# A change to a kernel

A Trainium2 kernel in raw Bass. Each change is traced through the code before it is run; then its result is given, and at the end why.

## The inputs

From the reference program:

~~~python
kernel_name = 'mk_lm_tower_d1_tok_ids1024_r4_3f8f19'
~~~

The reference program's inputs, by name, type and shape:

~~~text
x: int32 [32, 512]
L0_tok_tok_table: float32 [8000, 256]
L0_tok_pos_table: float32 [512, 256]
L0_tok_seg_table: float32 [2, 256]
L0_attn_wq: float32 [256, 256]
L0_attn_wk: float32 [256, 256]
L0_attn_wv: float32 [256, 256]
L0_attn_wgq: float32 [256, 128]
L0_attn_wgk: float32 [256, 128]
L0_attn_wgv: float32 [256, 128]
L0_attn_r_out_w: float32 [128, 256]
L0_attn_gate_local_w: float32 [16, 16]
L0_attn_gate_remote_w: float32 [16, 16]
L0_attn_w_out: float32 [256, 256]
L0_ffn_centroids: float32 [8, 256]
L0_ffn_ln_g: float32 [256]
L0_ffn_ln_b: float32 [256]
L0_ffn_w1: float32 [8, 256, 1024]
L0_ffn_b1: float32 [8, 1024]
L0_ffn_w2: float32 [8, 1024, 256]
L0_ffn_b2: float32 [8, 256]
~~~

## The kernel

This version passes the check below. Parts that the changes do not touch are left out, as marked.

~~~python
from contextlib import ExitStack
import numpy as np
import concourse.bass as bass
from concourse import mybir
from concourse.alu_op_type import AluOpType as ALU
F32 = mybir.dt.float32
BF16 = mybir.dt.bfloat16
I32 = mybir.dt.int32
U32 = mybir.dt.uint32
ACT = mybir.ActivationFunctionType
AX = mybir.AxisListType
P = 128
D = 256
KC = D // P
H = 16
HD = D // H
LH = 8
LD = LH * HD
NL = 64
W = 64
SEP = 102
EPS = 1e-5
NEG = -1e30
G = 4
NU = 5
BITS = 4
RADIX = 1 << BITS
DIGITS = 32 // BITS
TAKEN = -3e38
GT = 4
AHEAD = 3
HB = 4
OW = HD + 1
def packed(a):
    bits = (np.ascontiguousarray(a.reshape(P, -1), np.float32).view(np.uint32) >> 16).astype(np.uint16)
    return bits.view(np.float32)
def constants(S):
    i = np.arange(P)
    q = np.arange(W)
    tiles = S // P
    ident = np.eye(P, dtype=np.float32)
    parity = np.stack([(i // HD) % 2 == 0, (i // HD) % 2 == 1], 1).astype(np.float32)
    unit = np.stack([i % 32 == HD, i % 32 == 0], 1)
    before = i[:, None] < i[None, :]
    lane = np.broadcast_to(i[None, :], (P, P))
    f = lambda a: np.ascontiguousarray(a.reshape(P, -1).astype(np.float32))
    rows = 32 * np.arange(2)[None, :] + (i % 32)[:, None]
    onehot = rows[:, :, None] == q[None, None, :]
    r = rows[:, :, None]
    none = np.full((P, 2, W), NEG)
    prev_q, diag_q = np.where(q <= r, NEG, 0.0), np.where(q > r, NEG, 0.0)
# ... lines 52 to 54 left out
    odd_key = np.stack([np.concatenate([none, diag_k], 2), np.concatenate([prev_k, diag_k], 2)], 1)
    step = S // NL
    half, tile, lat = np.arange(2), np.arange(tiles), np.arange(NL)
    tok = P * tile[None, None, None, :] + W * half[None, :, None, None] + rows[:, None, :, None]
    lat_query = np.where(lat > tok[..., None] // step, NEG, 0.0)
    lat_key = np.where(r > np.arange(S) // step, NEG, 0.0)
    cols = [f(ident), f(parity * HD ** -0.5), f(parity), f(parity * (NL / S)), f(unit), f(before), f(lane), f(i),
            packed(onehot), packed(by_query), packed(even_key), packed(odd_key), packed(lat_query), packed(lat_key)]
    digit = np.arange(1, RADIX, dtype=np.int64)[None, :] << (32 - BITS * (1 + np.arange(DIGITS, dtype=np.int64)))[:, None]
    digits = np.broadcast_to(digit.astype(np.uint32).view(np.int32).reshape(1, -1), (P, DIGITS * (RADIX - 1)))
    return np.concatenate(cols, 1), [c.shape[1] for c in cols], np.ascontiguousarray(digits)
def tower(nc, ins, out, cin, din, widths, SEQS, S, V, F, E):
    TS = S // P
    TOK = SEQS * S
    NT = TOK // P
    C = TOK // E
    CT = C // P
    GR = CT // GT
    FC = F // P
    LC = min(8, NT // 8)
    LT = NT // LC
    assert S // NL * NL == S and TS == 4 and NT <= P and CT == GR * GT
    ctx = ExitStack()
    with ctx:
        attention = ExitStack()
        def sb(name, shape, dt=F32, stack=ctx):
            return stack.enter_context(nc.sbuf_tensor(name, shape, dt))
        def sba(name, shape, dt=F32):
            return sb(name, shape, dt, attention)
        def sem(name):
            return ctx.enter_context(nc.semaphore(name))
        h1_rows = nc.dram_tensor("h1_rows", [TOK, D], F32, kind="Internal").ap()
        h1_tiles = h1_rows.rearrange("(n p) d -> p n d", p=P)
        banks = ctx.enter_context(nc.psum_tensor("banks", [P, 4, 512], F32))
        S_ps, T_ps = [banks[:, j, :] for j in (0, 1)], [banks[:, j, :] for j in (2, 3)]
        O_ps = [ctx.enter_context(nc.psum_tensor(f"O_ps{j}", [P, 512], F32)) for j in range(2)]
        M_ps = [ctx.enter_context(nc.psum_tensor(f"M_ps{j}", [P, 512], F32)) for j in range(2)]
        cst = sb("cst", [P, sum(widths)])
        at = np.cumsum([0] + widths)
        (c_ident, c_query, c_parity, c_latent, c_unit, c_before, c_lane, c_part, onehot, by_query, even_key, odd_key,
         lat_query, lat_key) = (cst[:, int(at[n]):int(at[n + 1])] for n in range(len(widths)))
        onehot = onehot.bitcast(BF16).rearrange("p (r m) -> p r m", r=2)
        by_query = by_query.bitcast(BF16).rearrange("p (v r k) -> p v r k", v=2, r=2)
        even_key = even_key.bitcast(BF16).rearrange("p (r q) -> p r q", r=2)
        odd_key = odd_key.bitcast(BF16).rearrange("p (v r q) -> p v r q", v=2, r=2)
        lat_query = lat_query.bitcast(BF16).rearrange("p (a r t n) -> p a r t n", a=2, r=2, t=TS)
        lat_key = lat_key.bitcast(BF16).rearrange("p (r q) -> p r q", r=2)
        cen = sb("cen", [E, D])
        cenT = sb("cenT", [P, KC, E])
        ln_rows = sb("ln_rows", [2 * KC, P])
        ln = sb("ln", [P, 2 * KC])
        lnb_row = sb("lnb_row", [P, KC, P])
        kb = sb("kb", [P, E])
        idx_all = sb("idx_all", [P, TS, SEQS + AHEAD], I32)
        seg_all = sb("seg_all", [P, TS, SEQS + AHEAD])
# ... lines 110 to 112 left out
        mx = sb("mx", [P, 2, H])
        mxl = sb("mxl", [P, TS * LH])
        scr = sb("scr", [P, 1])
        rc = sb("rc", [P, H + LH])
        sg = sb("sg", [P, 2 * H])
        cl = sb("cl", [P, H])
# ... lines 119 to 168 left out
        wout = sba("wout", [P, KC, D + E])
        gates = sba("gates", [P, 2, D])
        gprod = sba("gprod", [P, KC, 2, D])
# ... lines 172 to 180 left out
        st0 = sba("st0", [P, 6])
# ... lines 182 to 257 left out
        s_setE = sem("s_setE")
# ... lines 259 to 263 left out
        s_xn = sem("s_xn")
# ... lines 265 to 274 left out
        s_O = sem("s_O")
# ... lines 276 to 282 left out
        def stand(eng):
            eng.sem_inc(s_stand, 1)
        TAKER = {"ET": "A", "RT": "A", "RO": "D", "MT": "A", "WO": "D", "MX": "A",
# ... lines 286 to 298 left out
        MAKE = ("ET", "Q", "K", "G", "PK", "PV", "V")
        TAIL = {"VAL": 6, "RT": 7, "RO": 7, "MT": 8, "WO": 8}
        EMBED_AT, IDX_AT, POOL_AT, NORM_AT = {5: 0, 6: 1, 7: 2, 8: 3}, 4, 2, {6: 0, 7: 1, 8: 2, 9: 3}
        def lag(task):
            name, t = task
            return (TAIL[name] + 2 * t) // len(plan) if name in TAIL else 0
        loop_tasks = [x for half in plan for x in half if x[0] != "VAL"]
        head_tasks = [x for x in loop_tasks if x[0] in MAKE]
        first_tasks = [x for x in loop_tasks if lag(x) == 0]
        ending_tasks = [x for x in loop_tasks if x[0] not in MAKE]
        last_tasks = [x for x in loop_tasks if lag(x) == 1]
        class Misc:
            def __init__(self, step, par=0):
                mine = lambda ts, e: sum(TAKER[x[0]] == e for x in ts)
                number = isinstance(step, int)
                if isinstance(step, str):
                    self.tasks, self.prev, known, more = head_tasks, [], [], 0
                elif number and step == 0:
                    self.tasks, self.prev, known, more = first_tasks, head_tasks, head_tasks, 0
                elif number and step == SEQS:
                    self.tasks, self.prev, known, more = last_tasks, ending_tasks, \
                        head_tasks + first_tasks + ending_tasks, SEQS - 2
                else:
                    self.tasks = ending_tasks if number and step == SEQS - 1 else loop_tasks
                    self.prev = first_tasks if number and step == 1 else loop_tasks
                    known, more = head_tasks + first_tasks, step - 1
                self.old = not (isinstance(step, str) or number and step == 0)
                self.new = self.tasks is not last_tasks
                self.make = self.tasks is not last_tasks and self.tasks is not ending_tasks
                self.n0 = more * len(loop_tasks) + len(known)
                if number and step == SEQS:
                    self.parity = self.n0 % 2
                else:
                    self.parity = (len(known) + (par + 1) * len(loop_tasks) * self.old) % 2
                self.before = {e: more * mine(loop_tasks, e) + mine(known, e) for e in "AD"}
            def here(self, task):
                return task in self.tasks
            def bank(self, task):
                return M_ps[(self.parity + self.tasks.index(task)) % 2]
            def done(self, task):
                if task in self.tasks:
                    return self.n0 + (self.tasks.index(task) + 1)
                return self.n0 - (len(self.prev) - self.prev.index(task) - 1)
            def free(self, eng, task):
                k = self.tasks.index(task) - 2
                if k >= 0:
                    e, count = TAKER[self.tasks[k][0]], self.out(self.tasks[k])
                elif self.prev:
                    e = TAKER[self.prev[k][0]]
                    count = self.before[e] - sum(TAKER[x[0]] == e for x in self.prev[len(self.prev) + k + 1:])
                else:
                    return
                eng.wait_ge(s_mA if e == "A" else s_mD, count)
            def out(self, task, reader=None):
                e = TAKER[task[0]]
                if task in self.tasks and (reader is None or self.tasks.index(task) < self.tasks.index(reader)):
                    k = self.tasks.index(task)
                    return self.before[e] + sum(TAKER[x[0]] == e for x in self.tasks[:k + 1])
                return self.out_before(task)
            def out_before(self, task):
                e = TAKER[task[0]]
                k = self.prev.index(task)
                return self.before[e] - sum(TAKER[x[0]] == e for x in self.prev[k + 1:])
            def end(self, e):
                return self.before[e] + sum(TAKER[x[0]] == e for x in self.tasks)
        LOADS = 20
        block = ctx.enter_context(nc.Block())
        @block.sync
        def _(sp):
            v1 = lambda a: a.rearrange("(c p) -> c p", p=P)
            v2 = lambda a: a.rearrange("(c p) n -> p c n", p=P)
            loads = [
                (xi[:, :], ins["x"]), (cst[:, :], cin), (digits[:, :, :].rearrange("p a b -> p (a b)"), din),
                (b1_rows[:, :], ins["b1"].rearrange("e (m p) -> (e m) p", p=P)),
                (segs[:, 0, :], ins["seg_table"][0:1, :].to_broadcast([P, D])),
                (segs[:, 1, :], ins["seg_table"][1:2, :].to_broadcast([P, D])),
                (P16[:, :, :], ins["pos_table"].rearrange("(t p) d -> p t d", p=P)),
                (wq[:, :, :], v2(ins["wq"])), (wk[:, :, :], v2(ins["wk"])),
                (wvg[:, :, 0:D], v2(ins["wv"])), (wgq[:, :, :], v2(ins["wgq"])),
                (wgk[:, :, :], v2(ins["wgk"])), (wgv[:, :, :], v2(ins["wgv"])),
                (wro[:, :], ins["r_out_w"]), (wout[:, :, 0:D], v2(ins["w_out"])),
                (gates[:, 0, :], ins["gate_local_w"].rearrange("(a h) d -> a (h d)", a=1).to_broadcast([P, D])),
                (gates[:, 1, :], ins["gate_remote_w"].rearrange("(a h) d -> a (h d)", a=1).to_broadcast([P, D])),
                (cen[:, :], ins["centroids"]),
                (ln_rows[0:KC, :], v1(ins["ln_g"])), (ln_rows[KC:2 * KC, :], v1(ins["ln_b"])),
# ... lines 384 to 387 left out
            def store(b, q):
                m = Misc(b, q % 2)
                for half in plan:
# ... lines 391 to 401 left out
                    for task in half:
                        name, t = task
                        if name == "WO" and m.here(task):
                            sp.wait_ge(s_mD, m.out(task))
                            sp.dma_start(h1_tiles[:, bass.ds(TS * (b - lag(task)) + t, 1), :],
                                         h1[:, t % 2, :].unsqueeze(1)).then_inc(s_h1out[t % 2], 16)
            store(0, 0)
            store(1, 1)
# ... lines 410 to 421 left out
            sp.dma_start(w2[:, :, :], w2_v[:, 0, :, :]).then_inc(s_w2, 16)
            sp.dma_start(b2[:, :], ins["b2"][0:1, :].to_broadcast([P, D])).then_inc(s_b2, 16)
            with sp.Fori(0, E - 1) as e:
                src1 = w1_v[:, bass.ds(e + 1, 1), :, :].rearrange("p a c f -> p (a c) f")
# ... lines 426 to 433 left out
        def pool_gather_rows(pool, n, t):
            if not (isinstance(n, int) and n == 0):
                pool.wait_ge(s_h0, TS * n + t - TS + 1)
            pool.wait_ge(s_idx, n + 1)
            stand(pool)
            nc.gpsimd.indirect_dma_start(
                rows[:, t, :], None, ins["tok_table"],
                bass.IndirectOffsetOnAxis(idx_now[:, t:t + 1], 0)).then_inc(s_rows[t], 16)
        def pool_norm(pool, n, t, hb, m):
            pool.wait_ge(s_var0, TS * n + t + 1)
            nc.gpsimd.tensor_tensor(out=rs0[:, t:t + 1], in0=ve0[:, t:t + 1], in1=mhalf[:, :],
                                    op=ALU.pow).then_inc(s_rs0, 1)
            pool.wait_ge(s_rs0, TS * n + t + 1)
            if m is not None:
                pool.wait_ge(s_misc, m.done(("ET", t)))
            stand(pool)
            nc.gpsimd.tensor_tensor(out=std0[:, hb, t:t + 1], in0=ve0[:, t:t + 1], in1=rs0[:, t:t + 1],
                                    op=ALU.mult).then_inc(s_std, 1)
            nc.gpsimd.tensor_scalar(xn[:, t, :], hres[:, hb, t, :], mv0[:, t, 0:1], rs0[:, t:t + 1],
                                    ALU.subtract, ALU.mult).then_inc(s_xn, 1)
        def pool_gather(pool, gi, q, idx, col):
            pool.wait_ge(s_fin, max(GT * gi, 1) if isinstance(gi, int) else GT * gi)
            stand(pool)
            half = (col // GT) % 2
            nc.gpsimd.indirect_dma_start(
                hrow[:, half, q, :], None, h1_rows,
                bass.IndirectOffsetOnAxis(idx[:, col:col + 1], 0)).then_inc(s_gr[q], 16)
# ... lines 461 to 494 left out
        def pool_power(pool, gi):
            pool.wait_ge(s_var2, gi + 1)
            nc.gpsimd.tensor_tensor(out=rs2[:, :, :], in0=ve2[:, :, :],
                                    in1=mhalf[:, :].unsqueeze(2).to_broadcast([P, 2, GT]), op=ALU.pow).then_inc(s_rs2, 1)
        @block.gpsimd
        def _(pool):
# ... lines 501 to 512 left out
            def sequence(b, q):
                m = Misc(b, q % 2)
                ahead = not isinstance(b, int) or b + 2 < SEQS
                for n, half in enumerate(plan):
                    if ahead and n in EMBED_AT:
                        pool_gather_rows(pool, b + 3, EMBED_AT[n])
                    if ahead and n in NORM_AT:
                        pool_norm(pool, b + 2, NORM_AT[n], (q + 2) % HB, m)
# ... lines 521 to 589 left out
        def act_exp(act, k, u, pair):
            act.wait_ge(s_ST, 2 * k + pair + 1)
            dst = latT if u == 0 else probT[(u - 1) % 2]
            nc.scalar.activation(dst[:, 2 * pair:2 * pair + 2, :], banks[:, 2 * pair:2 * pair + 2, :],
                                 ACT.Exp).then_inc(s_exp, 1)
        def act_rows(act, gi, q, half):
            if q == 0:
                act.wait_ge(s_scales, gi + 1)
            if q >= 2:
                act.wait_ge(s_yT, GT * gi + q - 1)
            nc.scalar.activation(y2[:, q % 2, :], hrow[:, half, q, :], ACT.Identity, scale=rs2[:, 0, q:q + 1],
                                 bias=nmr[:, 0, q:q + 1]).then_inc(s_y2, 1)
            nc.scalar.activation(hrow[:, half, q, :], hrow[:, half, q, :], ACT.Identity, scale=r1[:, q:q + 1],
                                 bias=nmr[:, 1, q:q + 1]).then_inc(s_scaled, 1)
        def act_group(act, gi, g):
            act_rows(act, gi, 0, g % 2)
            for q in range(GT):
                if q + 1 < GT:
                    act_rows(act, gi, q + 1, g % 2)
                act_transposed(act, gi, q, g)
        def act_transposed(act, gi, q, g):
            act.wait_ge(s_yT, GT * gi + q + 1)
            for c in range(KC):
                ins_ = nc.scalar.activation(hT[g % 2][:, c, q * P:(q + 1) * P], T_ps[q % 2][:, c * P:(c + 1) * P],
                                            ACT.Identity, scale=ln[:, c:c + 1], bias=ln[:, KC + c:KC + c + 1])
            ins_.then_inc(s_hT, 1)
        def act_expert(act, e, last):
            for g in range(GR):
                gi = GR * e + g
                if g == 0:
                    act.wait_ge(s_b1, e + 1)
                for m in range(FC):
                    act.wait_ge(s_l1, FC * gi + m + 1)
                    nc.scalar.activation(hid[:, m, :], S_ps[m % 2][:, 0:GT * P], ACT.Gelu_apprx_tanh,
                                         bias=b1[:, m:m + 1]).then_inc(s_hid, 1)
                if g + 1 < GR or not last:
                    act_group(act, gi + 1, g + 1 if g + 1 < GR else 0)
# ... lines 627 to 713 left out
        LPS = M_ps[1][:, 0:CT]
# ... lines 715 to 761 left out
        PE_PARTS = [("radix", k) for k in range(DIGITS)] + [("ties", 0), ("pos", 0)] + [("list", k) for k in range(LC)]
        DVE_PARTS = [(x, k) for k in range(DIGITS) for x in ("count", "digit")] + \
            [(x, 0) for x in ("cut", "ties", "pos", "places")] + [("list", k) for k in range(LC)] + [("numbers", 0)]
        def pe_rows(pe, gi, q):
            pe.wait_ge(s_y2, GT * gi + q + 1)
            if q >= 2:
                pe.wait_ge(s_hT, GT * gi + q - 1)
            else:
                pe.wait_ge(s_hid, 2)
            for c in range(KC):
                mm = nc.tensor.transpose(T_ps[q % 2][:, c * P:(c + 1) * P], y2[:, q % 2, c * P:(c + 1) * P], c_ident)
            mm.then_inc(s_yT, 1)
        def pe_expert(pe, e, last):
            for g in range(GR):
# ... lines 776 to 789 left out
                for q in range(GT):
# ... lines 791 to 793 left out
                    for m in range(FC):
                        if q == 0 and m >= FC - 2:
                            pe.wait_ge(s_hid, 2 + FC * gi + m + 1)
                        mm = nc.tensor.matmul(O_ps[q % 2][:, 0:D], hid[:, m, q * P:(q + 1) * P], w2[:, m, :],
                                              start=m == 0, stop=m == FC - 1)
                    mm.then_inc(s_l2, 1)
# ... lines 800 to 809 left out
        def _(pe):
            pe.wait_ge(s_load, 16 * LOADS)
            pe.wait_ge(s_init, 3)
            for t in range(TS):
                nc.tensor.transpose(M_ps[0][:, t * SEQS:(t + 1) * SEQS], xw[:, t * P:(t + 1) * P],
                                    c_ident[0:SEQS, 0:SEQS])
                nc.tensor.transpose(M_ps[0][:, (TS + t) * SEQS:(TS + t + 1) * SEQS], xs[:, t * P:(t + 1) * P],
                                    c_ident[0:SEQS, 0:SEQS])
            for c in range(KC):
                mm = nc.tensor.transpose(M_ps[1][:, c * E:(c + 1) * E], cen[:, c * P:(c + 1) * P], c_ident[0:E, 0:E])
            nc.tensor.transpose(M_ps[1][:, 128:128 + E * FC], b1_rows[:, :], c_ident[0:E * FC, 0:E * FC])
            mm = nc.tensor.transpose(M_ps[1][:, 32:32 + 2 * KC], ln_rows[:, :], c_ident[0:2 * KC, 0:2 * KC])
            mm.then_inc(s_setT, 1)
            pe.wait_ge(s_setE, 2)
            for c in range(KC):
                mm = nc.tensor.matmul(M_ps[1][:, 64:64 + E], lnb_row[:, c, :], cenT[:, c, :],
                                      start=c == 0, stop=c == KC - 1)
            mm.then_inc(s_setT, 1)
            pe.wait_ge(s_setE, 4)
            for c in range(KC):
                nc.tensor.matmul(O_ps[1][:, 0:E], lnb_row[:, c, :], cenT[:, c, :], start=c == 0, stop=c == KC - 1)
            for c in range(KC):
                for k in range(KC):
                    mm = nc.tensor.transpose(O_ps[0][:, (c * KC + k) * P:(c * KC + k + 1) * P],
                                             wout[:, k, c * P:(c + 1) * P], c_ident)
            mm.then_inc(s_setT, 1)
            pe.wait_ge(s_setE, 6)
            for k in range(KC):
                for c in range(KC):
                    mm = nc.tensor.matmul(O_ps[1][:, (1 + k) * E:(2 + k) * E], gprod[:, c, 0, k * P:(k + 1) * P],
                                          cenT[:, c, :], start=c == 0, stop=c == KC - 1)
            mm.then_inc(s_setT, 1)
            m = Misc("head")
            for task in head_tasks:
                pe_misc(pe, m, task, None)
            pe.wait_ge(s_setE, 8)
            strip = [slice(32 * g, 32 * (g + 1)) for g in range(G)]
            side = [slice(0, W), slice(W, P)]
            def top_scores(m, b, par, s):
                if s == 0:
                    pe.wait_ge(s_mA, m.out_before(("PK", 0)))
                elif s == 1:
                    pe.wait_ge(s_mA, m.out_before(("K", 1)))
                if not (isinstance(b, int) and NU * b + s < 2):
                    pe.wait_ge(s_exp, 2 * (NU * b + s - 1))
                t = s - 1
                for r in range(2):
                    for g in range(G):
                        for a in range(2):
                            if s == 0:
                                nc.tensor.matmul(banks[side[a], g, :].rearrange("p (j t n) -> p j t n", j=2, t=TS),
                                                 onehot[strip[g], r, :],
                                                 lat_query[strip[g], a, r, :, :].unsqueeze(1).to_broadcast([32, 2, TS, NL]),
                                                 start=r == 0, stop=False)
                            else:
                                nc.tensor.matmul(banks[side[a], g, :].rearrange("p (h k) -> p h k", h=G),
                                                 onehot[strip[g], r, :],
                                                 by_query[strip[g], min(t, 1) if a == 0 else 1, r, :].unsqueeze(1)
                                                 .to_broadcast([32, G, P]), start=r == 0, stop=False)
                for n in range(2 * TS if s == 0 else G):
                    j, c = divmod(n, TS if s == 0 else KC)
                    for g in range(G):
                        for a in range(2):
                            if s == 0:
                                at_ = c * P + a * W
                                mm = nc.tensor.matmul(banks[side[a], g, n * NL:(n + 1) * NL],
                                                      Gq[par][strip[g], j, at_:at_ + W], Gk[par][strip[g], j, :],
                                                      start=False, stop=n == 2 * TS - 1)
                            else:
                                at_ = t * P + a * W
                                mm = nc.tensor.matmul(banks[side[a], g, n * P:(n + 1) * P],
                                                      Qt[par][strip[g], j, c, at_:at_ + W],
                                                      Kt[par][strip[g], j, c, at_:at_ + P],
                                                      start=False, stop=n == G - 1)
                        if g % 2 and n == (2 * TS if s == 0 else G) - 1:
                            mm.then_inc(s_S, 1)
            def key_scores(b, par, u, drained):
                pe.wait_ge(s_max, drained)
                pe.wait_ge(s_low[u], 32 * b + 32)
                t = u - 1
                for r in range(2):
                    for g in range(G):
                        for a in range(2):
                            if u == 0:
                                nc.tensor.matmul(banks[side[a], g, :], onehot[strip[g], r, :], lat_key[strip[g], r, :],
                                                 start=r == 0, stop=False)
                            else:
                                keys = odd_key[strip[g], min(t, 1), r, :] if a else even_key[strip[g], r, :]
                                nc.tensor.matmul(banks[side[a], g, :].rearrange("p (h k) -> p h k", h=G),
                                                 onehot[strip[g], r, :], keys.unsqueeze(1).to_broadcast([32, G, P]),
                                                 start=r == 0, stop=False)
                if u == 0:
                    for j in range(2):
                        for g in range(G):
                            mm = nc.tensor.matmul(banks[side[j], g, :], Gk[par][strip[g], j, :], Gq[par][strip[g], j, :],
                                                  start=False, stop=True)
                            if j and g % 2:
                                mm.then_inc(s_ST, 1)
                    return
                at_ = t * P
                for n in range(G):
                    j, c = divmod(n, KC)
                    for g in range(G):
                        k, q = Kt[par][strip[g], j, c, :], Qt[par][strip[g], j, c, :]
                        nc.tensor.matmul(banks[side[0], g, n * P:(n + 1) * P], k[:, W + at_:P + at_], q[:, at_:at_ + P],
                                         start=False, stop=n == G - 1)
                        nc.tensor.matmul(banks[side[1], g, n * P:n * P + W], k[:, at_:W + at_], q[:, at_:at_ + W],
                                         start=False, stop=False)
                    for g in range(G):
                        k, q = Kt[par][strip[g], j, c, :], Qt[par][strip[g], j, c, :]
                        mm = nc.tensor.matmul(banks[side[1], g, n * P + W:(n + 1) * P], k[:, P + at_:P + W + at_],
                                              q[:, at_ + W:at_ + P], start=False, stop=n == G - 1)
                        if n == G - 1 and g % 2:
                            mm.then_inc(s_ST, 1)
            def values(b, par, t):
                pe.wait_ge(s_O, TS * b + t + 1)
                pe.wait_ge(s_exp, 2 * (NU * b + t + 2))
                for n in range(G):
                    j, c = divmod(n, KC)
                    for g in range(G):
                        h = 8 * c + 2 * g + j
                        for a, vals in ((0, Ve[par]), (1, Vo[par])):
                            nc.tensor.matmul(O_ps[t % 2][side[a], h * OW:(h + 1) * OW],
                                             probT[t % 2][:, g, n * P + a * W:n * P + (a + 1) * W],
                                             vals[:, t, h, :], start=True, stop=True)
                for g in range(G):
                    at_ = (H + 2 * g) * OW
                    for a in range(2):
                        mm = nc.tensor.matmul(O_ps[t % 2][side[a], at_:at_ + 2 * OW],
                                              latT[:, g, t * P + a * W:t * P + (a + 1) * W],
                                              bdV[par][:, g, :, :].rearrange("p a d -> p (a d)"), start=True, stop=True)
                mm.then_inc(s_PV, 1)
            def sequence(b, q):
                par = q % 2
                m = Misc(b, par)
                def half(n):
                    for task in plan[n]:
                        name, t = task
                        if name == "VAL":
                            if m.old if lag(task) else m.new:
                                if lag(task) == 0 and t == 0:
                                    pe.wait_ge(s_mA, m.out_before(("V", TS - 1)))
                                    pe.wait_ge(s_mD, m.out_before(("PV", 0)))
                                values(b - lag(task), (par + lag(task)) % 2, t)
                        else:
                            pe_misc(pe, m, task, b)
                for s in range(NU):
                    if m.new:
                        top_scores(m, b, par, s)
                    half(2 * s)
                    if m.old if s == 0 else m.new:
                        drained = 2 * (NU * b + s + 1) if m.new else 2 * NU * SEQS
                        if s == 0:
                            key_scores(b - 1, 1 - par, NU - 1, drained)
                        else:
                            key_scores(b, par, s - 1, drained)
                    half(2 * s + 1)
            sequence(0, 0)
# ... lines 968 to 982 left out
        CH = {"n": 0}
        def chain(dve, ins_, base=0):
            CH["n"] += 1
            ins_.then_inc(s_v, 1)
            dve.wait_ge(s_v, base + CH["n"])
        def dve_indices(dve, n):
            for t in range(TS):
                if not (isinstance(n, int) and n == 0):
                    dve.wait_ge(s_rows[t], 16 * n)
            if not (isinstance(n, int) and n == 0):
                nc.vector.tensor_copy(seg_now[:, :].unsqueeze(2), seg_all[:, :, bass.ds(n - 1, 1)])
            nc.vector.tensor_copy(idx_now[:, :].unsqueeze(2), idx_all[:, :, bass.ds(n, 1)]).then_inc(s_idx, 1)
            dve.wait_ge(s_idx, n + 1)
        def dve_embed(dve, n, t, hb, base):
            res = hres[:, hb, t, :]
            dve.wait_ge(s_rows[t], 16 * n + 16)
            chain(dve, nc.vector.scalar_tensor_tensor(out=res, in0=rows[:, t, :], scalar=float(D) ** 0.5,
                                                      in1=P16[:, t, :], op0=ALU.mult, op1=ALU.add), base)
            nc.vector.scalar_tensor_tensor(out=res, in0=D16[:, :], scalar=seg_now[:, t:t + 1],
                                           in1=res, op0=ALU.mult, op1=ALU.add).then_inc(s_h0, 1)
            dve.wait_ge(s_h0, TS * n + t + 1)
            stand(dve)
            chain(dve, nc.vector.bn_stats(st0[:, :], res), base)
            stand(dve)
            chain(dve, nc.vector.bn_aggr(mv0[:, t, :], st0[:, :]), base)
            nc.vector.tensor_scalar(ve0[:, t:t + 1], mv0[:, t, 1:2], EPS, None, ALU.add).then_inc(s_var0, 1)
        def dve_latents(dve, m, base):
            dve.wait_ge(s_mA, m.out(("ET", TS - 1)))
            chain(dve, nc.vector.tensor_reduce(
                xp[:, :, 0, :], x1T[:, :, :].rearrange("p c (n k) -> p c n k", n=NL), AX.X, ALU.add), base)
            nc.vector.tensor_copy(xp[:, :, 1, :], xp[:, :, 0, :]).then_inc(s_xp, 1)
        def dve_tops(dve, k, s):
            for pair in range(2):
                dve.wait_ge(s_S, 2 * k + pair + 1)
                width = H if s == 0 else 2 * G
                tops = mxl[:, pair * H:(pair + 1) * H] if s == 0 else mx[:, s % 2, pair * 2 * G:(pair + 1) * 2 * G]
                nc.vector.tensor_reduce(tops.rearrange("p (g h) -> p g h", g=2),
                                        banks[:, 2 * pair:2 * pair + 2, :].rearrange("p g (h k) -> p g h k", h=width // 2),
                                        AX.X, ALU.max).then_inc(s_max, 1)
        def dve_misc(dve, m, task, b, q, base):
            name, t = task
            if name == "VAL" or TAKER[name] != "D" or not m.here(task):
                return
            nx = 1 - q % 2
            bt = None if b is None else b - lag(task)
# ... lines 1028 to 1036 left out
            elif name == "RO":
                nc.vector.tensor_tensor(r2[:, :, :], bank[:, 0:D].rearrange("p (h d) -> p h d", h=H),
                                        sg[:, H:2 * H].unsqueeze(2).to_broadcast([P, H, HD]), ALU.mult).then_inc(s_mD, 1)
                dve.wait_ge(s_mD, m.out(task))
                nc.vector.tensor_tensor(mix[:, :].rearrange("p (h d) -> p h d", h=H), loc[:, :, :], r2[:, :, :],
                                        ALU.add).then_inc(s_mix, 1)
            elif name == "WO":
                dve.wait_ge(s_h1out[t % 2], 16 * (TS // 2 * bt + t // 2) + 16)
                dve.wait_ge(s_std, TS * bt + t + 1)
                stand(dve)
                nc.vector.scalar_tensor_tensor(
                    out=score[:, :, bass.ds(TS * bt + t, 1)], in0=ga[1 - (nx + lag(task)) % 2][:, t, :].unsqueeze(2),
                    scalar=std0[:, (q - lag(task)) % HB, t:t + 1], in1=bank[:, D:D + E].unsqueeze(2),
                    op0=ALU.mult, op1=ALU.add)
                nc.vector.tensor_tensor(h1[:, t % 2, :], hres[:, (q - lag(task)) % HB, t, :],
                                        bank[:, 0:D], ALU.add).then_inc(s_mD, 1)
                dve.wait_ge(s_mD, m.out(task))
                chain(dve, nc.vector.bn_stats(st1[:, :], h1[:, t % 2, :]), base)
                stand(dve)
                chain(dve, nc.vector.bn_aggr(mv1[:, :], st1[:, :]), base)
                nc.vector.tensor_scalar(ve_all[:, bass.ds(TS * bt + t, 1)], mv1[:, 1:2], 1.0 + EPS, EPS * EPS,
                                        ALU.mult, ALU.add).then_inc(s_var1, 1)
        def dve_outputs(dve, b, par, t, base):
            O = O_ps[t % 2][:, 0:(H + LH) * OW].rearrange("p (h d) -> p h d", d=OW)
            dve.wait_ge(s_PV, TS * b + t + 1)
            nc.vector.tensor_scalar(sg[:, :], gt[par][:, t, :], 0.5, 0.5, ALU.mult, ALU.add)
            chain(dve, nc.vector.reciprocal(rc[:, :].unsqueeze(2), O[:, :, HD:OW]), base)
            nc.vector.tensor_tensor(rem[:, :, :], O[:, H:, 0:HD],
                                    rc[:, H:].unsqueeze(2).to_broadcast([P, LH, HD]), ALU.mult).then_inc(s_rem, 1)
            chain(dve, nc.vector.tensor_tensor(cl[:, :], rc[:, 0:H], sg[:, 0:H], ALU.mult), base)
            nc.vector.tensor_tensor(loc[:, :, :], O[:, 0:H, 0:HD],
                                    cl[:, :].unsqueeze(2).to_broadcast([P, H, HD]), ALU.mult).then_inc(s_O, 1)
        def dve_as_float(dve, src, dst, width, base):
            chain(dve, nc.vector.tensor_scalar(flip[:, 0:width], src, 31, -1 << 31,
                                               ALU.arith_shift_right, ALU.bitwise_or), base)
            chain(dve, nc.vector.scalar_tensor_tensor(out=dst, in0=src, scalar=0x7FFFFFFF, in1=flip[:, 0:width],
                                                      op0=ALU.bitwise_xor, op1=ALU.bitwise_xor), base)
        def dve_choice(dve, n, part, k, base):
            if part == "count":
                if k == 0:
                    chain(dve, nc.vector.scalar_tensor_tensor(
                        out=act_s[:, :].unsqueeze(1), in0=taken[:, :].unsqueeze(1), scalar=TAKEN,
                        in1=score[:, bass.ds(n, 1), :], op0=ALU.mult, op1=ALU.add), base)
                    chain(dve, nc.vector.memset(thr[:, :], 0), base)
                chain(dve, nc.vector.tensor_tensor(cand[:, :], digits[:, k, :],
                                                   thr[:, :].to_broadcast([P, RADIX - 1]), ALU.bitwise_or), base)
                dve_as_float(dve, cand[:, :], cval[:, :], RADIX - 1, base)
                for c in range(RADIX - 1):
# ... lines 1085 to 1087 left out
            elif part == "digit":
                dve.wait_ge(s_total, DIGITS * n + k + 1)
                chain(dve, nc.vector.tensor_scalar(over[:, :], M_ps[0][:, 0:RADIX - 1], float(C), None,
                                                   ALU.is_ge, ALU.add, accum_out=nover[:, :]), base)
                chain(dve, nc.vector.tensor_scalar(delta[:, :], nover[:, :], float(2 ** (32 - BITS * (k + 1))), None,
# ... lines 1093 to 1095 left out
            elif part == "cut":
                dve_as_float(dve, thr[:, :], cval[:, 0:1], 1, base)
                T_ = cval[:, 0:1].bitcast(F32)
# ... lines 1099 to 1139 left out
        def dve_prefix(dve, base):
            totals = M_ps[0][:, P:P + NT]
            chain(dve, nc.vector.tensor_copy(rank[:, :], totals), base)
            chain(dve, nc.vector.tensor_tensor_scan(cum[:, :], rank[:, :], zeros[:, :], 0.0, ALU.add, ALU.add), base)
            chain(dve, nc.vector.tensor_tensor(cum[:, :], cum[:, :], rank[:, :], ALU.subtract), base)
            chain(dve, nc.vector.tensor_tensor(rank[:, :], cum[:, :], M_ps[0][:, 0:NT], ALU.add), base)
        def dve_stats(dve, gi, half, base):
# ... lines 1147 to 1156 left out
            nc.vector.tensor_scalar(ve2[:, 0, :].unsqueeze(2), mv2[:, :, 1:2], 1.0 + EPS, EPS * EPS, ALU.mult, ALU.add)
            nc.vector.tensor_scalar(ve2[:, 1, :].unsqueeze(2), mv2[:, :, 1:2], EPS, None, ALU.add).then_inc(s_var2, 1)
        def dve_scales(dve, gi, base):
            dve.wait_ge(s_rs2, gi + 1)
            nc.vector.tensor_scalar(r1[:, :], rs2[:, 1, :], 1.0, None, ALU.add)
            nc.vector.scalar_tensor_tensor(out=nmr[:, :, :], in0=mv2[:, :, 0].unsqueeze(1).to_broadcast([P, 2, GT]),
                                           scalar=-1.0, in1=rs2[:, :, :], op0=ALU.mult, op1=ALU.mult)\
                .then_inc(s_scales, 1)
        def dve_expert(dve, e, last, base):
            dve.wait_ge(s_hid, 2 + FC * GR * e)
            nc.vector.tensor_copy(b1[:, :].unsqueeze(1), b1_all[:, bass.ds(e, 1), :]).then_inc(s_b1, 1)
            for g in range(GR):
                gi = GR * e + g
# ... lines 1170 to 1193 left out
        def _(dve):
# ... lines 1195 to 1205 left out
            nc.vector.memset(zeros[:, :], 0.0)
            for par in range(2):
                nc.vector.memset(Kt[par][:, :, :, 0:W], 0.0)
                nc.vector.memset(Vo[par][:, :, :, HD:OW], 1.0)
                chain(dve, nc.vector.memset(Ve[par][:, :, :, :], 0.0))
                nc.vector.memset(Ve[par][:, :, :, HD:OW], 1.0)
                chain(dve, nc.vector.memset(bdV[par][:, :, :, :], 0.0))
                nc.vector.memset(bdV[par][0:NL, :, 0, HD:OW], 1.0)
                nc.vector.memset(bdV[par][NL:P, :, 1, HD:OW], 1.0)
            chain(dve, nc.vector.tensor_tensor(P16[:, :, :], P16[:, :, :],
                                               segs[:, 0:1, :].to_broadcast([P, TS, D]), ALU.add))
            chain(dve, nc.vector.tensor_tensor(D16[:, :], segs[:, 1, :], segs[:, 0, :], ALU.subtract))
            chain(dve, nc.vector.tensor_scalar(P16[:, :, :], P16[:, :, :], float(D) ** 0.5, None, ALU.mult))
            chain(dve, nc.vector.tensor_scalar(D16[:, :], D16[:, :], float(D) ** 0.5, None, ALU.mult))
            for j in range(2):
                chain(dve, nc.vector.tensor_tensor(gprod[:, :, j, :], wq[:, :, :],
                                                   gates[:, j:j + 1, :].to_broadcast([P, KC, D]), ALU.mult))
                nc.vector.tensor_reduce(wvg[:, :, D + H * j:D + H * (j + 1)],
                                        gprod[:, :, j, :].rearrange("p c (h d) -> p c h d", h=H), AX.X, ALU.add)
            nc.vector.memset(mx[:, :, :], 0.0).then_inc(s_init, 2)
            dve.wait_ge(s_setT, 1)
            nc.vector.tensor_copy(idx_all[:, :, 0:SEQS], M_ps[0][:, 0:TS * SEQS].rearrange("p (t b) -> p t b", t=TS))
            numbers = M_ps[0][:, 0:TS * SEQS].rearrange("p (t b) -> p t b", t=TS)[:, :, 0:1]
            nc.vector.tensor_copy(idx_all[:, :, SEQS:SEQS + AHEAD], numbers.to_broadcast([P, TS, AHEAD]))
            nc.vector.memset(seg_all[:, :, SEQS:SEQS + AHEAD], 0.0)
            nc.vector.tensor_copy(seg_all[:, :, 0:SEQS],
                                  M_ps[0][:, TS * SEQS:2 * TS * SEQS].rearrange("p (t b) -> p t b", t=TS))
            for c in range(KC):
                nc.vector.tensor_copy(lnb_row[:, c, :], M_ps[1][:, 32 + KC + c:33 + KC + c].to_broadcast([P, P]))
            nc.vector.tensor_copy(ln[:, :], M_ps[1][:, 32:32 + 2 * KC])
            nc.vector.tensor_copy(b1_all[:, :, :], M_ps[1][:, 128:128 + E * FC].rearrange("p (e m) -> p e m", e=E))
            nc.vector.tensor_copy(cenT[:, :, :], M_ps[1][:, 0:KC * E].rearrange("p (c e) -> p c e", c=KC))\
                .then_inc(s_setE, 2)
            dve.wait_ge(s_setT, 2)
            nc.vector.tensor_copy(kb[:, :], M_ps[1][:, 64:64 + E])
            nc.vector.memset(lnb_row[:, :, :], 1.0 / D)
            nc.vector.tensor_tensor(cenT[:, :, :], cenT[:, :, :],
                                    ln[:, 0:KC].unsqueeze(2).to_broadcast([P, KC, E]), ALU.mult).then_inc(s_setE, 2)
            dve.wait_ge(s_setE, 4)
            nc.vector.memset(st0[:, :], 0.0).then_inc(s_O, 2)
            nc.vector.memset(st1[:, :], 0.0).then_inc(s_h1out[0], 16)
            nc.vector.memset(mv1[:, :], 0.0).then_inc(s_h1out[1], 16)
            m = Misc("head")
            dve_indices(dve, 0)
            dve.wait_ge(s_setT, 3)
            chain(dve, nc.vector.tensor_tensor(cenT[:, :, :], cenT[:, :, :],
                                               O_ps[1][:, 0:E].unsqueeze(1).to_broadcast([P, KC, E]), ALU.subtract))
            nc.vector.tensor_copy(gprod[:, :, 0, :], O_ps[0][:, :].rearrange("p (c k) -> p c k", c=KC))
            nc.vector.tensor_copy(wvg[:, :, D + 2 * H:D + 2 * H + E], cenT[:, :, :]).then_inc(s_setE, 2)
            dve_indices(dve, 1)
            for t in range(TS):
                dve_embed(dve, 0, t, 0, 0)
            dve.wait_ge(s_setT, 4)
            nc.vector.tensor_copy(wout[:, :, D:D + E], O_ps[1][:, E:E + KC * E].rearrange("p (k e) -> p k e", k=KC))\
                .then_inc(s_setE, 2)
            dve_indices(dve, 2)
            dve_latents(dve, m, 0)
            for task in head_tasks:
                dve_misc(dve, m, task, None, 1, 0)
            for t in range(TS):
                dve_embed(dve, 1, t, 1, 0)
            def sequence(b, q, base):
                m = Misc(b, q % 2)
                ahead = not isinstance(b, int) or b + 2 < SEQS
                for n, half in enumerate(plan):
                    if m.new and n % 2 == 0:
                        dve_tops(dve, NU * b + n // 2, n // 2)
                    for task in half:
                        name, t = task
                        if name == "VAL" and (m.old if lag(task) else m.new):
                            dve_outputs(dve, b - lag(task), (q + lag(task)) % 2, t, base)
                    if m.make and n == POOL_AT:
# ... lines 1278 to 1285 left out
            PER = CH["n"]
            sequence(1, 1, 0)
            PER = CH["n"] - PER
            base = CH["n"]
            CH["n"] = 0
            with dve.Fori(0, (SEQS - 4) // HB) as i:
                for r in range(HB):
                    sequence(HB * i + 2 + r, (2 + r) % HB, HB * PER * i + base)
            assert CH["n"] == HB * PER, CH["n"]
            base += PER * (SEQS - 4)
            CH["n"] = 0
# ... lines 1297 to 1306 left out
            nc.vector.memset(mx[:, :, :], 0.0).then_inc(s_fin, GT)
            nc.vector.memset(st0[:, :], 0.0).then_inc(s_free, 2)
            for part, k in DVE_PARTS:
                dve_choice(dve, 0, part, k, base)
# ... lines 1311 to 1321 left out
NAMES = {"x": "x", "tok_table": "L0_tok_tok_table", "pos_table": "L0_tok_pos_table", "seg_table": "L0_tok_seg_table",
# ... lines 1323 to 1327 left out
def kernel(**inputs):
# ... lines 1329 to 1331 left out
    seqs, S = given["x"].shape
    E, _, F = given["w1"].shape
# ... lines 1334 to 1336 left out
    for name, a in given.items():
        arrays[f"in_{name}"] = a
        aps[name] = nc.dram_tensor(f"in_{name}", a.shape, mybir.dt.from_np(a.dtype), kind="ExternalInput").ap()
    out = nc.dram_tensor("out_rows", [seqs * S, D], F32, kind="ExternalOutput").ap()
# ... lines 1341 to 1344 left out
~~~

## The check

Each version is built for the chip and then run in the instruction-level simulator with its race detector on. The run must end, and the outputs must be finite and agree with the reference within bounds. A version can fail by a data race, a semaphore race, a deadlock, NaN or inf, wrong values, a read of memory that it has not written, or a refusal by the build. The simulator fills memory that was never written with NaN and refuses most reads of bytes that still belong to an earlier tile.

## Change 1, to the kernel above

~~~diff
--- before.py
+++ after.py
@@ -30,6 +30,7 @@
 GT = 4
 AHEAD = 3
 HB = 4
+MB = 3
 OW = HD + 1
 def packed(a):
     bits = (np.ascontiguousarray(a.reshape(P, -1), np.float32).view(np.uint32) >> 16).astype(np.uint16)
@@ -87,8 +88,9 @@
         h1_tiles = h1_rows.rearrange("(n p) d -> p n d", p=P)
         banks = ctx.enter_context(nc.psum_tensor("banks", [P, 4, 512], F32))
         S_ps, T_ps = [banks[:, j, :] for j in (0, 1)], [banks[:, j, :] for j in (2, 3)]
-        O_ps = [ctx.enter_context(nc.psum_tensor(f"O_ps{j}", [P, 512], F32)) for j in range(2)]
-        M_ps = [ctx.enter_context(nc.psum_tensor(f"M_ps{j}", [P, 512], F32)) for j in range(2)]
+        V_ps = ctx.enter_context(nc.psum_tensor("V_ps", [P, 512], F32))
+        M_ps = [ctx.enter_context(nc.psum_tensor(f"M_ps{j}", [P, 512], F32)) for j in range(MB)]
+        O_ps = [V_ps, M_ps[2]]
         cst = sb("cst", [P, sum(widths)])
         at = np.cumsum([0] + widths)
         (c_ident, c_query, c_parity, c_latent, c_unit, c_before, c_lane, c_part, onehot, by_query, even_key, odd_key,
@@ -326,21 +328,19 @@
                 self.new = self.tasks is not last_tasks
                 self.make = self.tasks is not last_tasks and self.tasks is not ending_tasks
                 self.n0 = more * len(loop_tasks) + len(known)
-                if number and step == SEQS:
-                    self.parity = self.n0 % 2
-                else:
-                    self.parity = (len(known) + (par + 1) * len(loop_tasks) * self.old) % 2
+                assert len(loop_tasks) % MB == 0
+                self.parity = len(known) % MB
                 self.before = {e: more * mine(loop_tasks, e) + mine(known, e) for e in "AD"}
             def here(self, task):
                 return task in self.tasks
             def bank(self, task):
-                return M_ps[(self.parity + self.tasks.index(task)) % 2]
+                return M_ps[(self.parity + self.tasks.index(task)) % MB]
             def done(self, task):
                 if task in self.tasks:
                     return self.n0 + (self.tasks.index(task) + 1)
                 return self.n0 - (len(self.prev) - self.prev.index(task) - 1)
             def free(self, eng, task):
-                k = self.tasks.index(task) - 2
+                k = self.tasks.index(task) - MB
                 if k >= 0:
                     e, count = TAKER[self.tasks[k][0]], self.out(self.tasks[k])
                 elif self.prev:
@@ -929,13 +929,13 @@
                     for g in range(G):
                         h = 8 * c + 2 * g + j
                         for a, vals in ((0, Ve[par]), (1, Vo[par])):
-                            nc.tensor.matmul(O_ps[t % 2][side[a], h * OW:(h + 1) * OW],
+                            nc.tensor.matmul(V_ps[side[a], h * OW:(h + 1) * OW],
                                              probT[t % 2][:, g, n * P + a * W:n * P + (a + 1) * W],
                                              vals[:, t, h, :], start=True, stop=True)
                 for g in range(G):
                     at_ = (H + 2 * g) * OW
                     for a in range(2):
-                        mm = nc.tensor.matmul(O_ps[t % 2][side[a], at_:at_ + 2 * OW],
+                        mm = nc.tensor.matmul(V_ps[side[a], at_:at_ + 2 * OW],
                                               latT[:, g, t * P + a * W:t * P + (a + 1) * W],
                                               bdV[par][:, g, :, :].rearrange("p a d -> p (a d)"), start=True, stop=True)
                 mm.then_inc(s_PV, 1)
@@ -1057,7 +1057,7 @@
                 nc.vector.tensor_scalar(ve_all[:, bass.ds(TS * bt + t, 1)], mv1[:, 1:2], 1.0 + EPS, EPS * EPS,
                                         ALU.mult, ALU.add).then_inc(s_var1, 1)
         def dve_outputs(dve, b, par, t, base):
-            O = O_ps[t % 2][:, 0:(H + LH) * OW].rearrange("p (h d) -> p h d", d=OW)
+            O = V_ps[:, 0:(H + LH) * OW].rearrange("p (h d) -> p h d", d=OW)
             dve.wait_ge(s_PV, TS * b + t + 1)
             nc.vector.tensor_scalar(sg[:, :], gt[par][:, t, :], 0.5, 0.5, ALU.mult, ALU.add)
             chain(dve, nc.vector.reciprocal(rc[:, :].unsqueeze(2), O[:, :, HD:OW]), base)
@@ -1242,7 +1242,7 @@
             nc.vector.tensor_tensor(cenT[:, :, :], cenT[:, :, :],
                                     ln[:, 0:KC].unsqueeze(2).to_broadcast([P, KC, E]), ALU.mult).then_inc(s_setE, 2)
             dve.wait_ge(s_setE, 4)
-            nc.vector.memset(st0[:, :], 0.0).then_inc(s_O, 2)
+            nc.vector.memset(st0[:, :], 0.0).then_inc(s_O, 1)
             nc.vector.memset(st1[:, :], 0.0).then_inc(s_h1out[0], 16)
             nc.vector.memset(mv1[:, :], 0.0).then_inc(s_h1out[1], 16)
             m = Misc("head")
~~~

### Trace

1. The diff, in order.
- `MB = 3` is a new constant.
- PSUM: `O_ps` pair and `M_ps` pair become `V_ps`, `M_ps[0..2]`, with `O_ps = [V_ps, M_ps[2]]`.
- `Misc.parity` becomes `len(known) % MB`, with `assert len(loop_tasks) % MB == 0`; `bank` rotates modulo 3; `free` looks back `MB` tasks.
- `values` writes `V_ps` for every t; `dve_outputs` reads `V_ps`.
- The setup increment of `s_O` goes from 2 to 1.

2. PSUM space. `banks` is [P, 4, 512] F32: 4 banks. Before: 4 + 2 + 2 = 8. After: 4 + 1 + 3 = 8. The PSUM page gives 8 banks of 2 KiB, so the total fits exactly. `V_ps` use: (16 + 8) * 17 = 408 columns, under 512.

3. `s_O` in `values`. The wait `pe.wait_ge(s_O, TS * b + t + 1)` is not changed by the diff. Before: seed 2, so unit k = TS*b+t waits for k+1, meaning k-1 outputs finished, i.e. unit k-2, which used the same of two banks. After: seed 1, waiting k+1 means k outputs finished, i.e. unit k-1 is read. With one bank that is what is needed. First trip k=0: wait 1, seed 1, passes. k=1: wait 2, after `loc` of unit 0. k=5: wait 6, after output 4. Does the `loc` increment also cover the `rem` read and the reciprocal? They precede it on the DVE; the reciprocal is chained, and `cl` after `rem` is chained by `s_v`. The `rem` op has its own `s_rem` increment, with the chained `cl` following it. The engine is a strict FIFO by the PSUM page; `rem` was equally covered by the later `s_O` increment before, and the completion follows issue order on that queue. PE then waits on the later instruction.

4. Does the tighter `s_O` wait form a cycle? Unit k on PE needs output k-1 on DVE, which needs `s_PV` >= k, given by PE's earlier `values` k-1. DVE order per half: tops, outputs, then misc tasks. Could the DVE, before output k-1, wait for something PE makes only after `values` k? `values` k-1 and k sit in different VAL entries of `plan` (lines left out). In DVE's list of a half, all VAL outputs come before that half's misc tasks, while PE runs the half in task order. If two VALs lay in one half, PE would run VAL k-1, tasks, VAL k; DVE output k-1 waits only `s_PV` k, then output k. DVE output k needs PV k, preceded on PE by tasks between, whose `free` waits may need DVE takers in that same half; that would have been a risk already. With `TAIL` "VAL": 6 and lag `(6 + 2*t)//len(plan)`, VAL t sits at half 6+2t, in modulo `len(plan)`; NU = 5 makes 10 halves (`half(2 * s)`), so t=0,1 at halves 6, 8 and t=2,3 at 10, 12, that is halves 0, 2 of the next sequence. They are two halves apart. Before output k-1 at the DVE are tops of that even half, which require `top_scores`, issued on PE before that half. So output k-1 depends only on PE work up to its own half. No cycle arises.

5. Does another consumer count `s_O`? `s_O` is printed only in the seed, `values` and `dve_outputs`; `act_misc`, `pe_choice` and others are partly omitted, and absolute waits there, such as a wait for TS*SEQS+2, cannot be seen. The choice phase uses M_ps; a wait on the end of outputs there would go through `s_mA`/`s_mD` ends plausibly, but it is unseen.

6. The number of loop tasks. Is it a multiple of 3? The assert refuses otherwise. The names are ET, RT, RO, MT, WO, MX, Q, K, G, PK, PV, V and possibly more; counts are in omitted lines. The old parity formula `(par + 1) * len(loop_tasks)` allows odd or even. Per t: ET, RT, RO, MT, WO for four tiles make 20; others unknown. The deciding lines are left out; the deliberate assertion indicates a divisible count but does not prove it.

7. Parity for each step. For `step == 0`: known = head_tasks, first bank len(head) % 3. For a loop step: `known` = head + first, n0 = (step-1)*L + len(known); as L % 3 == 0, n0 % 3 = len(known) % 3. For SEQS: known = head + first + ending, more = SEQS-2; n0 congruent to len(known). Are the sequences counted right? Sequences 1..SEQS-2 are loop tasks, SEQS-1 ending: matches. SEQS-1 itself: more = SEQS-2, known head+first. Good. So bank = global index % 3 throughout, `step` symbolic or not.

8. `free` at look-back 3. For task index 0: k = -3, `self.prev[-3]`, and `self.prev[len+k+1:]` = the last two, subtracted. For k=-1: slice `prev[len:]` is empty, count = before. Task 3: k=0, count = out(tasks[0]). So each waits for the taker of the task three earlier, same bank. If `prev` holds fewer than 3 tasks it would fail; head_tasks contain ET of four tiles, first_tasks and others are long. For "head" with `prev` empty: returns without wait for tasks 0, 1, 2.

9. Head tasks 0..2 use M_ps[0], M_ps[1], M_ps[2], with no `free` wait. Now M_ps[2] is O_ps[1], used in setup. Who reads it, and is that ordered before head task 2? Readers: `cenT - O_ps[1][:, 0:E]`, with its chain, then `s_setE` to 6; and `wout[:, :, D:D + E]` copied from `O_ps[1][:, E:...]`, which increments `s_setE` by 2, to 8. PE waits `pe.wait_ge(s_setE, 6)` before the gprod matmuls into `O_ps[1]`, then increments `s_setT`, then `m = Misc("head")` and `for task in head_tasks: pe_misc(...)`, and only after that `pe.wait_ge(s_setE, 8)`. So head task 2 writes M_ps[2] with nothing in the printed lines making PE wait for the `wout` copy.

10. Could an indirect wait order it? Head tasks need x1T from ET, which needs xn from Pool, after `s_var0` from `dve_embed(dve, 0, t, 0, 0)` for t = 0..3. Those embeds precede `dve.wait_ge(s_setT, 4)` and the `wout` copy on DVE. The first tasks by name are ET (waiting on `s_xn`), whose embeds come before the copy on the DVE. Is head task 2 an ET? `MAKE` lists ET first and the loop order comes from `plan`; xp requires all ETs, K/Q need x1T, and four ET tiles must precede K. Whichever it is, an ET at t=2 needs `xn` for t=2, from `s_var0` 3, before the copy. The DVE copy waits only for `s_setT` 4, which PE posts just ahead of the head tasks. A task behind a G task, needing `s_xp` from `dve_latents`, would be ordered after the copy, because `dve_latents` comes later on the DVE; but that needs all ETs through `m.out(("ET", TS - 1))`, and four ETs precede it, so index 2 is at most an ET or something not depending on xp.

11. How does it show? PE writes M_ps[2] while DVE reads columns E..3E of it, same bank, same quadrants. An ET needs KC transposes of 128 columns, overlapping columns E..3E. If PE is first, wrong wout also follows; but the accesses are unordered, which the race detector reports. `pe_misc` lies in omitted lines; a wait on `s_setE` 8 inside it for head tasks is not visible, and the printed `pe.wait_ge(s_setE, 8)` after the head tasks argues against one.

12. Also `gprod` matmul into O_ps[1] follows the cenT read through `s_setE` 6: closed. O_ps[0]=V_ps transposes are read before `s_setE` 6; the first `values` comes later: closed. Expert phase: `O_ps[1]` = M_ps[2] after the last sequence, and the choice phase separates them, with M_ps[0], M_ps[1] still used.

13. Weighing: the rotation and `s_O` close. The setup read of `O_ps[1]` by the `wout` copy against head task 2's write into the same bank is left unordered, since the wait for 8 stands after the head loop. Forecast: data race.

Verdict before the run: it fails with a data race (chance of passing: 14 in 100).

### Result

The version failed with a data race.

~~~text
PsumBankConflict: PSUM bank conflict (core 0): PE WRITE(M_ps2) and the earlier DVE READ(M_ps2) both use PSUM bank 7, partitions 0-31, and nothing orders them: the earlier instruction is DVE instruction #76 and engine PE is only synchronized with DVE instructions through #72.
Prior Instruction I-12384 : DVE TensorCopy out=[dt.float32@wout_set+256:[[528, 128], [264, 2], [1, 8]]] in=[dt.float32@M_ps2_set+8:[[512, 128], [1, 16]]]  update:S[s_setE]+=2
Current Instruction I-3360 :  PE Matmult wait:S[s_xn]>=3 out=[dt.float32@M_ps2_set:[[512, 128], [1, 128]]] in=[dt.float32@cst_set:[[2121, 128], [1, 128]], dt.float32@xn_set+512:[[1024, 128], [1, 128]]] start_tensor_calc=True stop_tensor_calc=True is_transpose=True tile_size=(128, 128) tile_position=(0, 0) 
~~~

## Trying a fix

Steps 9 to 11 found it: DVE #76 is the `wout` copy reading `M_ps2` columns 8 to 23; the PE transpose waiting `s_xn>=3` writes columns 0 to 127, ordered only through #72. The existing `s_setE` wait for 8 must precede the head tasks.

~~~diff
--- before.py
+++ after.py
@@ -840,8 +840,8 @@
                                           cenT[:, c, :], start=c == 0, stop=c == KC - 1)
             mm.then_inc(s_setT, 1)
+            pe.wait_ge(s_setE, 8)
             m = Misc("head")
             for task in head_tasks:
                 pe_misc(pe, m, task, None)
-            pe.wait_ge(s_setE, 8)
             strip = [slice(32 * g, 32 * (g + 1)) for g in range(G)]
             side = [slice(0, W), slice(W, P)]
~~~

The wait for 8 now stands before every head write, so the `wout` copy has finished reading `M_ps[2]`. No cycle is visible: the copy needs the sequence-0 embeds and `s_setT` 4, which PE posts before waiting. The rotation and the `s_O` seed look consistent. The remaining risk is a hidden fault where the left-out choice or expert lines reuse the banks, or count `s_O`; a pass is more likely. Chance of passing: 77 in 100.

The patched version passed the check.

The pass confirms that the copy's order was the fault; the patched version was not run on a chip. The fault is cured with more order than needed. The cause says the wait "must precede the head tasks", but it is needed only from the third on: the first two write `M_ps[0]` and `M_ps[1]`. Their possible overlap with the end of the last embed and the copy is given up. The forecast's doubt about bank reuse rested on left-out lines.

## Why change 1 failed

The rule is in the message and the Trainium skill's PSUM page: two engines in one bank and quadrant at once collide on trn2. On a chip the run could therefore end with an error and wrong data if the accesses overlap in time, and a late copy could read transposed data (not run). Before the change `O_ps[1]` was a bank of its own that no head task wrote.

The trace in hindsight. The forecast was right. Steps 9 and 10 decided it, and the message confirms that the task is the third ET, which step 10 left open. Steps 5 and 6 rested on left-out lines; the build reaching the simulator settles that the assert on `len(loop_tasks) % MB` holds. Step 4 took the shape of `plan` from `TAIL` and the half count. The patched version keeps the rotation and the `s_O` seed of 1, so those raise no objection in the simulator. Step 8's lookback arithmetic recounts correctly.

To carry over. When two PSUM names come to share one bank, check that each access under one name is ordered against each access under the other by another engine in the same quadrants, setup code included, and look at where the wait that orders them stands.
